# A change to a kernel

A Trainium2 kernel in Tile for eight cores. Each change is traced through the code before it is run; then its result is given, and at the end why.

## The inputs

From the reference program:

~~~python
kernel_name = 'mk_sandwich_d1_jaxref_r4_25b501'
~~~

The reference program's inputs, by name, type and shape, before any split over the cores:

~~~text
L0_attn_hidden_states: bfloat16 [16, 512, 256]
L0_attn_Wq: bfloat16 [256, 256]
L0_attn_bq: bfloat16 [256]
L0_attn_Wk: bfloat16 [256, 256]
L0_attn_bk: bfloat16 [256]
L0_attn_Wv: bfloat16 [256, 256]
L0_attn_bv: bfloat16 [256]
L0_ffn_ln_gamma: bfloat16 [256]
L0_ffn_ln_beta: bfloat16 [256]
L0_ffn_abel_w: bfloat16 [256, 256]
L0_ffn_abel_b: bfloat16 [256]
L0_ffn_moe_gate_w: bfloat16 [256, 8]
L0_ffn_moe_gate_b: bfloat16 [8]
L0_ffn_ew1: bfloat16 [8, 256, 512]
L0_ffn_eb1: bfloat16 [8, 512]
L0_ffn_ew2: bfloat16 [8, 512, 256]
L0_ffn_eb2: bfloat16 [8, 256]
L0_ffn_gens: bfloat16 [3, 256, 256]
L0_ffn_gc_w: bfloat16 [512, 1]
L0_ffn_gc_b: bfloat16 [1]
~~~

## The kernel

This version passes the check below. Parts that the changes do not touch are left out, as marked.

~~~python
import heapq
from contextlib import ExitStack
import concourse.bass as bass
import concourse.tile as tile
from concourse import mybir
BF = mybir.dt.bfloat16
F32 = mybir.dt.float32
F32R = mybir.dt.float32r
I32 = mybir.dt.int32
A = mybir.ActivationFunctionType
OP = mybir.AluOpType
PSUM = bass.MemoryType.PSUM
X = mybir.AxisListType.X
EPS = 1e-5
NSQ = 3
NT = 15
CORES = [list(range(8))]
def input_shard_spec():
    return {"L0_attn_hidden_states": (("core_a", "core_b", "hbm"), None, None)}
S177 = 177.0 ** 0.5
X3 = 2.0 / 3
X1 = X3 * (1 + S177) / 88
# ... lines 23 to 28 left out
PIECES = (((0, 0, 512, 0),),
          ((1, 0, 320, 192), (3, 0, 128, 64), (3, 320, 384, 0)),
          ((2, 192, 384, 0), (2, 0, 128, 192), (3, 384, 512, 320), (2, 384, 448, 448)))
PV = (((0, 0, 0, (0,)), (1, 2, 0, (0,)), (2, 4, 0, (0,)), (3, 6, 0, (0,))),
      ((0, 3, 0, (1,)), (1, 5, 0, (1,)), (2, 7, 1, (1, 1)), (0, 1, 0, (3,)), (2, 0, 2, (3, 0))),
      ((0, 3, 0, (2,)), (1, 0, 2, (2, 0)), (2, 1, 0, (2,)), (3, 7, 1, (2, 1)), (3, 5, 0, (3,))))
VZ = {(1, 1): 0, (2, 0): 1, (2, 1): 2, (3, 0): 3}
def kernel(tc, ins, outs):
    with ExitStack() as st:
        v = build(tc, ins, outs, st)
        with ExitStack() as fs:
            flag = ffn(v, fs, True)
        with tc.If(flag > 0):
            with ExitStack() as fs:
                ffn(v, fs, False)
def build(tc, ins, outs, st):
    nc = tc.nc
    W = {k[3:]: v for k, v in ins.items()}
# ... lines 47 to 49 left out
    cp = st.enter_context(tc.tile_pool(name="const", bufs=1))
    wp = st.enter_context(tc.tile_pool(name="work", bufs=2))
    xs = cp.tile([128, 2, 4, 256], BF, name="xs")
    wraw = cp.tile([128, 3, 2, 256], BF, name="wraw")
    def load_x(b, eng):
        eng.dma_start(out=xs[:, b, 1:4, :], in_=x[b, 64:448, :].rearrange("(t p) d -> p t d", p=128))
    def load_x0(b, eng):
        eng.dma_start(out=xs[0:64, b, 0, :], in_=x[b, 448:512, :])
        eng.dma_start(out=xs[64:128, b, 0, :], in_=x[b, 0:64, :])
    def load_w(i, n, eng):
        eng.dma_start(out=wraw[:, i], in_=W[n].rearrange("(o p) d -> p o d", p=128))
# ... lines 61 to 65 left out
    vec = cp.tile([48, 128], BF, name="vec")
# ... lines 67 to 69 left out
    bvb = cp.tile([128, 256], BF, name="bvb")
# ... lines 71 to 75 left out
    gens = cp.tile([128, 2, 256], BF, name="gens")
# ... lines 77 to 81 left out
    abw = cp.tile([128, 2, 264], BF, name="abw")
    nc.sync.dma_start(out=abw[:, :, 0:256], in_=W["ffn_abel_w"].rearrange("(k p) d -> p k d", p=128))
    nc.sync.dma_start(out=abw[:, :, 256:264], in_=W["ffn_moe_gate_w"].rearrange("(k p) d -> p k d", p=128))
    rowb = cp.tile([128, 264], BF, name="rowb")
# ... lines 86 to 88 left out
    gcb = cp.tile([128, 256], BF, name="gcb")
    nc.sync.dma_start(out=gcb[:], in_=W["ffn_gc_w"].rearrange("d o -> o d")[:, 0:256].broadcast_to([128, 256]))
    gcbias = cp.tile([128, 1], BF, name="gcbias")
    nc.sync.dma_start(out=gcbias[:], in_=W["ffn_gc_b"].rearrange("(o d) -> o d", o=1).broadcast_to([128, 1]))
    eb2 = cp.tile([8, 256], BF, name="eb2")
    nc.sync.dma_start(out=eb2[:], in_=W["ffn_eb2"][:, :])
    w1 = cp.tile([128, 8, 2, 512], BF, name="w1")
    w2 = cp.tile([128, 8, 4, 256], BF, name="w2")
# ... lines 97 to 100 left out
    zs = nc.dram_tensor("moe_zs", [NT * 128, 256], BF)
    ys = nc.dram_tensor("moe_ys", [NT * 128, 256], F32)
    ident = cp.tile([128, 128], BF, name="ident")
# ... lines 104 to 106 left out
    onesr = cp.tile([1, 128], BF, name="onesr")
    dve.memset(onesr[:], 1.0)
    dz = cp.tile([128, 512], BF, name="dz")
    dve.memset(dz[:], 0.0)
    epst = cp.tile([128, 1], F32, name="epst")
# ... lines 112 to 115 left out
    apl = ps.enter_context(tc.tile_pool(name="apl", bufs=1))
    scp = ps.enter_context(tc.tile_pool(name="scp", bufs=3, space=PSUM))
    ctp = ps.enter_context(tc.tile_pool(name="ctp", bufs=1, space=PSUM))
    gnp = ps.enter_context(tc.tile_pool(name="gnp", bufs=1, space=PSUM))
    gb = lambda n: gnp.tile([128, 512], F32, name=n, tag="genb")
    gbh = lambda n: gnp.tile([128, 1024], BF, name=n, tag="genb")
    sct = lambda n: scp.tile([128, 2, 512], F32, name=n, tag="sc")
    ctref = [ctp.tile([128, 512], F32, name="ct", tag="ct")]
    def warm(n, cols=512):
        p = sct("warm")
        for _ in range(n):
            pe.matmul(p[:, 0, 0:cols], lhsT=dz[:, 0:128], rhs=dz[:, 0:cols], start=True, stop=True)
    def warm_ct(n):
        for _ in range(n):
            pe.matmul(ctref[0][:, 272:512], lhsT=dz[:, 0:128], rhs=dz[:, 0:240], start=False, stop=True, skip_group_check=True)
    wT = apl.tile([128, 3, 2, 256], BF, name="wT")
    NP = 4
    pbuf = [apl.tile([128, 19, 64], BF, name=f"pbuf{i}") for i in range(NP)]
    va = [apl.tile([128, 4, 16, 17], BF, name=f"va{b}") for b in range(2)]
    vz = [apl.tile([128, 4, 16, 17], BF, name=f"vz{b}") for b in range(2)]
    qT = [apl.tile([128, 2, 2, 512], BF, name=f"qT{b}") for b in range(2)]
    kT = [apl.tile([128, 2, 512], BF, name=f"kT{b}") for b in range(2)]
    xn = [apl.tile([128, 4, 256], BF, name=f"xn{b}") for b in range(2)]
    xnT = [apl.tile([128, 2, 512], BF, name=f"xnT{b}") for b in range(2)]
    iota8 = cp.tile([128, 8], F32, name="iota8")
    base8 = cp.tile([128, 8], F32, name="base8")
    ones8 = cp.tile([128, 8], F32, name="ones8")
    off8 = cp.tile([128, 8], F32, name="off8")
    thr = cp.tile([128, 3], F32, name="thr")
    tri = cp.tile([128, 128], BF, name="tri")
    onesq = cp.tile([128, 128], BF, name="onesq")
    ebase = cp.tile([128, 4], F32, name="ebase")
    neghalf = cp.tile([128, 4], F32, name="neghalf")
    pool.memset(neghalf[:], -0.5)
    identx = cp.tile([128, 128], F32, name="identx")
    identf = cp.tile([128, 128], F32R, name="identf")
    qmask = cp.tile([128, 2], F32, name="qmask")
    pi = cp.tile([128, 2], mybir.dt.int32, name="pi")
# ... lines 154 to 156 left out
    def pool_setup(b):
        if b == 0:
            for t in pbuf:
                pool.memset(t[:, 0, :], 0.0)
                pool.memset(t[:, 1:19, :].rearrange("p (s c) w -> p s c w", s=2)[:, :, 8, :], 0.0)
        pool.memset(va[b][:, :, :, 16:17], 1.0)
        pool.memset(vz[b][:], 0.0)
# ... lines 164 to 179 left out
    def prow(dst, var):
        tv = wp.tile([128, 4], F32, name="rs_e")
        pool.tensor_scalar(tv[:], var, EPS, None, op0=OP.add)
        pool.tensor_tensor(dst, tv[:], neghalf[:], op=OP.pow)
    def stats(src, n, name):
        bn = wp.tile([128, 4, 6], F32, name="bn")
        mv = wp.tile([128, 4, 2], F32, name="mv_" + name)
        for t in range(n):
            dve.bn_stats(bn[:, t, :], src(t))
        for t in range(n):
            dve.bn_aggr(mv[:, t, :], bn[:, t, :])
        return mv
    def w_transposes(i, tp):
        for k in range(2):
            for o in range(2):
                pe.transpose(tp[:, (k * 2 + o) * 128:(k * 2 + o + 1) * 128], wraw[:, i, o, k * 128:(k + 1) * 128], ident[:])
    vecT = cp.tile([128, 48], F32, name="vecT")
    vecb = cp.tile([128, 2], F32, name="vecb")
# ... lines 198 to 200 left out
    def xn_apply(b, t, mv, r, eng):
        eng.tensor_scalar(xn[b][:, t, :], xs[:, b, t, :], mv[:, t, 0:1], r[:, t:t + 1], op0=OP.subtract, op1=OP.mult)
    def q_evac(b, m, par, c0, n, p):
        dve.tensor_scalar(qT[b][:, par, m, c0:c0 + n], p, vecb[:, m:m + 1], qmask[:, par:par + 1], op0=OP.add, op1=OP.mult)
    def qk_mm(b, m, i, c0, n, p):
        for k in range(2):
            pe.matmul(p, lhsT=wT[:, i, k, m * 128:(m + 1) * 128], rhs=xnT[b][:, k, c0:c0 + n], start=(k == 0), stop=(k == 1))
    def bg_qk(b, m):
        p = gb("k_ps")
        qk_mm(b, m, 1, 0, 512, p[:])
        dve.tensor_copy(kT[b][:, m, :], p[:])
        yield
        p = gb("q_ps")
        qk_mm(b, m, 0, 0, 512, p[:])
        q = wp.tile([128, 512], BF, name="qtmp")
        dve.tensor_scalar(q[:], p[:], vecb[:, m:m + 1], None, op0=OP.add)
        for par in range(2):
            dve.tensor_scalar(qT[b][:, par, m, :], q[:], qmask[:, par:par + 1], None, op0=OP.mult)
    def v_part(b, tt, p):
        for u in range(2):
            t = 2 * tt + u
            for k in range(2):
                pe.matmul(p[:, u * 256:u * 256 + 256], lhsT=xnT[b][:, k, t * 128:(t + 1) * 128], rhs=wT[:, 2, k, :],
                          start=(k == 0), stop=(k == 1))
        dve.tensor_tensor(va[b][:, 2 * tt:2 * tt + 2, :, 0:16], p.rearrange("p (t h d) -> p t h d", t=2, d=16),
                          bvb[:].rearrange("p (h d) -> p h d", d=16).unsqueeze(1).broadcast_to([128, 2, 16, 16]), op=OP.add)
        for (t, up), i in VZ.items():
            if t // 2 == tt:
                lo = 64 * up
                pool.tensor_copy(vz[b][lo:lo + 64, i], va[b][lo:lo + 64, t])
    def bg_v(b):
        for tt in range(2):
            v_part(b, tt, gb("v_ps")[:])
            yield
    ctxn = [cp.tile([128, 4, 256], F32, name=f"ctxn{b}") for b in range(2)]
    rec = [cp.tile([128, 4, 4, 4], F32, name=f"rec{b}") for b in range(2)]
# ... lines 237 to 257 left out
    def expo(u):
        act.activation(u["pb"][:, 1:19, :].rearrange("p (s c) w -> p s (c w)", s=2)[:, :, 0:512],
                       u["sc"][:], A.Exp, scale=0.25)
    def pv(u):
        b, m, par, pb = u["b"], u["m"], u["par"], u["pb"]
        if u["first"]:
            ctref[0] = ctp.tile([128, 512], F32, name="ct", tag="ct")
# ... lines 265 to 277 left out
    x2 = [cp.tile([128, 4, 256], F32, name=f"x2_{b}") for b in range(2)]
    zT = [cp.tile([128, 2, 512], BF, name=f"zT{b}") for b in range(2)]
    sc1 = [cp.tile([128, 4, 2], F32, name=f"sc1_{b}") for b in range(2)]
    WT = [cp.tile([8, 512], BF, name=f"WT{b}") for b in range(2)]
    Wd = [cp.tile([128, 4, 8], F32, name=f"Wd{b}") for b in range(2)]
    def mid(b, gb, gbh, routed):
        split = False
        mv = stats(lambda t: ctxn[b][:, t, :], 4, "ln2")
        r = wp.tile([128, 4], F32, name="r_ln2")
        prow(r[:], mv[:, :, 1])
        yield 3.4
        for t in range(4):
            if split and t > 1:
                pool.tensor_scalar(x2[b][:, t, :], ctxn[b][:, t, :], r[:, t:t + 1], None, op0=OP.mult)
                pool.tensor_tensor(x2[b][:, t, :], x2[b][:, t, :], xs[:, b, t, :], op=OP.add)
            else:
                dve.scalar_tensor_tensor(x2[b][:, t, :], ctxn[b][:, t, :], r[:, t:t + 1], xs[:, b, t, :],
                                         op0=OP.mult, op1=OP.add)
        dve.scalar_tensor_tensor(sc1[b][:, :, 1], mv[:, :, 0], -1.0, r[:], op0=OP.mult, op1=OP.mult)
        yield 2.8 if split else 1.5
        mv2 = stats(lambda t: x2[b][:, t, :], 4, "ln3")
        r2 = wp.tile([128, 4], F32, name="r2")
        v2 = wp.tile([128, 4], F32, name="v2")
# ... lines 301 to 303 left out
        z = wp.tile([128, 4, 256], BF, name="z")
        for t in range(4):
            (pool if split and t > 1 else dve).tensor_scalar(z[:, t, :], x2[b][:, t, :], mv2[:, t, 0:1], r2[:, t:t + 1],
                                                             op0=OP.subtract, op1=OP.mult)
        prow(sc1[b][:, :, 0], mv2[:, :, 1])
        yield 2.8 if split else 1.6
        tp = gbh("ztp")
        for k in range(2):
            for t in range(4):
# ... lines 313 to 315 left out
        yield 2.0
        lg = gb("lg")
        for t in range(4):
            o = lg[:, t * 8:t * 8 + 8]
            for k in range(2):
                pe.matmul(o, lhsT=zT[b][:, k, t * 128:(t + 1) * 128], rhs=abw[:, k, 256:264], start=(k == 0), stop=False)
            pe.matmul(o, lhsT=onesq[:], rhs=rowb[:, 256:264], start=False, stop=True)
        L = wp.tile([128, 4, 8], F32, name="L")
        dve.tensor_copy(L[:], lg[:, 0:32].rearrange("p (t e) -> p t e", e=8))
        mx = wp.tile([128, 4, 8], F32, name="mx")
        mi = wp.tile([128, 4, 8], mybir.dt.uint32, name="mi")
# ... lines 327 to 330 left out
        d = wp.tile([128, 4], F32, name="dd")
        dve.tensor_tensor(d[:], mx[:, :, 1], mx[:, :, 0], op=OP.subtract)
        dve.tensor_scalar(d[:], d[:], -80.0, None, op0=OP.max)
        dx = wp.tile([128, 4], F32, name="dx")
        pool.tensor_tensor(dx[:], ebase[:], d[:], op=OP.pow)
        ww = wp.tile([128, 4, 2], F32, name="ww")
        s = wp.tile([128, 4], F32, name="ds")
        pool.tensor_scalar(s[:], dx[:], 1.0, None, op0=OP.add)
        idf = wp.tile([128, 4, 2], F32, name="idf")
        dve.tensor_copy(idf[:], mi[:, :, 0:2])
        oh = wp.tile([128, 4, 2, 8], F32, name="oh")
        ohw = wp.tile([128, 4, 2, 8], F32, name="ohw")
        dve.tensor_tensor(oh[:], idf[:].unsqueeze(3).broadcast_to([128, 4, 2, 8]),
                          iota8[:].unsqueeze(1).unsqueeze(1).broadcast_to([128, 4, 2, 8]), op=OP.is_equal)
        if routed:
            yield from route(z, oh, gb)
        else:
            yield 4
        dve.reciprocal(ww[:, :, 0], s[:])
# ... lines 350 to 353 left out
        if routed:
            dve.tensor_copy(w0[:], ww[:])
    def w_transpose(b, gbh):
        wt_ps = gbh("wt_ps")
        for t in range(4):
            pe.transpose(wt_ps[0:8, t * 128:(t + 1) * 128], Wb[b][:, t, :], ident[:])
        dve.tensor_copy(WT[b][:], wt_ps[0:8, 0:512])
    Wb = [cp.tile([128, 4, 8], BF, name=f"Wb{b}") for b in range(2)]
    w0 = cp.tile([128, 4, 2], F32, name="w0")
    slot = cp.tile([128, 4, 2], I32, name="slot")
    ovexp = cp.tile([1, 8], I32, name="ovexp")
    zg = cp.tile([128, NT - 4, 256], BF, name="zg")
    onehot = cp.tile([128, 4, 4, 128], BF, name="onehot")
    iota128 = cp.tile([128, 128], BF, name="iota128")
    ztok = []
    zgT = cp.tile([128, 2, (NT + 1) * 128], BF, name="zgT")
    def route(z, oh, gb):
        M = wp.tile([128, 4, 8], BF, name="M")
# ... lines 372 to 381 left out
        r3 = rk[:, 0:32].rearrange("p (t e) -> p t e", e=8)
        bc = lambda a: a[:].unsqueeze(1).broadcast_to([128, 4, 8])
        gt = wp.tile([128, 8, 3], F32, name="gt")
        dve.tensor_tensor(gt[:], rk[:, 32:40].unsqueeze(2).broadcast_to([128, 8, 3]),
                          thr[:].unsqueeze(1).broadcast_to([128, 8, 3]), op=OP.is_gt)
        rb = wp.tile([128, 4, 8], F32, name="rb")
        ov = wp.tile([128, 8], F32, name="ov")
        dve.tensor_reduce(ov[:], gt[:], axis=X, op=OP.add)
        dve.tensor_tensor(rb[:], r3, bc(base8), op=OP.add)
        end = wp.tile([128, 8], F32, name="end")
        dve.tensor_tensor_scan(end[:], ones8[:], ov[:], 0.0, op0=OP.mult, op1=OP.add)
        dl = wp.tile([128, 8], F32, name="dl")
        dve.tensor_tensor(dl[:], end[:], ov[:], op=OP.subtract)
        dve.scalar_tensor_tensor(dl[:], dl[:], 128.0, off8[:], op0=OP.mult, op1=OP.add)
        pos = wp.tile([128, 4, 8], F32, name="pos")
        dve.scalar_tensor_tensor(pos[:], r3, 128.0, bc(dl), op0=OP.is_ge, op1=OP.mult)
        dve.tensor_tensor(pos[:], pos[:], rb[:], op=OP.add)
        ps_ = wp.tile([128, 4, 2, 8], F32, name="ps_")
        dve.tensor_tensor(ps_[:], oh[:], pos[:].unsqueeze(2).broadcast_to([128, 4, 2, 8]), op=OP.mult)
        sf = wp.tile([128, 4, 2], F32, name="sf")
# ... lines 402 to 404 left out
        for k in range(2):
            for t in range(4):
                i = pool.indirect_dma_start(out=zs[:, :], out_offset=bass.IndirectOffsetOnAxis(ap=slot[:, t, k:k + 1], axis=0),
                                            in_=z[:, t, :], in_offset=None)
                for q in prev:
                    tc.declare_no_dep(i.ins, q, reason="each token and choice has its own row")
                prev.append(i.ins.name)
        zv = zs[:, :].rearrange("(s p) d -> p s d", p=128)
# ... lines 413 to 415 left out
        rr = wp.tile([128, 4, 4], F32, name="rr")
        dve.scalar_tensor_tensor(rr[:], M[:, :, 0:4], -1000.0, r3[:, :, 0:4], op0=OP.mult, op1=OP.add)
        dve.tensor_scalar(rr[:], rr[:], 1000.0, None, op0=OP.add)
        cmp = wp.tile([1, 8, 8], F32, name="cmp")
        dve.tensor_tensor(cmp[:], end[0:1, :].unsqueeze(1).broadcast_to([1, 8, 8]),
                          iota8[0:1, :].unsqueeze(2).broadcast_to([1, 8, 8]), op=OP.is_le)
        oe = wp.tile([1, 8], F32, name="oe")
# ... lines 423 to 430 left out
    def gathered0(gb, i, eng):
        p = gb("zg0")
        for k in range(2):
            for t in range(4):
                pe.matmul(p[:, k * 256:k * 256 + 256], lhsT=ztok[0][:, t, k * 128:(k + 1) * 128],
                          rhs=onehot[:, t, 2 * i:2 * i + 2, :].rearrange("p e s -> p (e s)"), start=(t == 0), stop=(t == 3))
        for k in range(2):
            dst = zgT[:, k, 256 * i:256 * i + 256]
            if eng[k] is dve:
                dve.tensor_scalar(dst, p[:, k * 256:k * 256 + 256], gam(k), bet(k), op0=OP.mult, op1=OP.add)
            else:
                act.activation(dst, p[:, k * 256:k * 256 + 256], A.Identity, scale=gam(k), bias=bet(k))
    def gathered(gbh):
        for g in range(1, 4):
            n = min(4, NT - 4 * g)
            tp = gbh("zgtp")
            for k in range(2):
                for s in range(n):
                    pe.transpose(tp[:, k * 512 + s * 128:k * 512 + (s + 1) * 128], zg[:, 4 * g - 4 + s, k * 128:(k + 1) * 128], ident[:])
            dve.tensor_scalar(zgT[:, 0, g * 512:g * 512 + n * 128], tp[:, 0:n * 128], gam(0), bet(0), op0=OP.mult, op1=OP.add)
            act.activation(zgT[:, 1, g * 512:g * 512 + n * 128], tp[:, 512:512 + n * 128], A.Identity, scale=gam(1), bias=bet(1))
            yield 1.5
    Rx = cp.tile([128, 2, 264], BF, name="Rx")
    ex_all = cp.tile([128, 8, 260], F32R, name="ex_all")
    mine = cp.tile([128, 260], F32R, name="mine")
    chk = cp.tile([128, 4], F32, name="chk")
    onesf = cp.tile([128, 2], F32R, name="onesf")
    epl = ps.enter_context(tc.tile_pool(name="epl", bufs=1))
    et = lambda n: epl.tile([128, 512], F32R, name=n)
    k_ = lambda t: t.rearrange("p (k c) -> p k c", k=2)
    def prod(gb, lT, r):
        p = gb("ex_ps")
        lk = k_(lT) if len(lT.shape) == 2 else lT
        for m in range(2):
            for k in range(2):
                pe.matmul(p[:, m * 256:(m + 1) * 256], lhsT=lk[:, k, m * 128:(m + 1) * 128], rhs=k_(r)[:, k, :],
                          start=(k == 0), stop=(k == 1))
        return p[:]
    def check_sums(b):
        g = wp.tile([128, 64], F32, name="chk_t")
        r = rec[b][:].rearrange("p a c d -> p (a c d)")
        dve.tensor_scalar(g[:], r, 2.0 ** -80, None, op0=OP.is_ge)
        dve.scalar_tensor_tensor(g[:], r, 2.0 ** 60, g[:], op0=OP.is_le, op1=OP.mult, accum_out=chk[:, b:b + 1])
    def expm_local(NSQ, gb, gbh, et):
# ... lines 475 to 478 left out
        pool.tensor_scalar(xB[:], g2d, X1 * 2.0 ** -NSQ, None, op0=OP.mult)
        tp = gbh("gtp")
        for k in range(2):
            for o in range(2):
# ... lines 483 to 509 left out
        F, FT = [A2, xB], [A2T, U]
# ... lines 511 to 526 left out
        R = FT[NSQ % 2]
        for k in range(2):
            blk = R[:, k * 256 + k * 128:k * 256 + k * 128 + 128]
            dve.tensor_tensor(blk, blk, ident[:], op=OP.add)
        half = act.snap((act.partition_id() // 3) % 2, min_val=0, max_val=1)
        act.activation(mine[:, 0:256].unsqueeze(1), R[:].rearrange("p (k c) -> p k c", k=2)[:, bass.ds(half, 1), :], A.Copy)
        act.activation(mine[:, 256:260], chk[:], A.Copy)
        yield
        with tc.collective(replica_groups=CORES, shared_outs=[ex_all[:]], sems=1) as cc:
# ... lines 536 to 538 left out
    def expm_join(gb, et, fast):
        ET = lambda g: ex_all[:, g:g + 4:3, 0:256]
# ... lines 541 to 552 left out
        for g in (2, 1, 0):
# ... lines 554 to 558 left out
            if g:
                v = wp.tile([128, 4], F32R, name=f"jv{g}")
                dve.tensor_copy(v[:], p[:, 0:4])
            else:
                pv_ = p[:, 0:4].rearrange("p (k a) -> p k a", a=2)[:, :, 0:1]
                dve.tensor_copy(Rx[:, :, 256:257], pv_)
                dve.tensor_tensor(Rx[:, :, 257:258], pv_, Rx[:, :, 256:257], op=OP.subtract)
            yield
            if g:
                p = prod(gb, ET(g - 1), E2[:] if g == 2 else G[:])
                if g == 2:
                    dve.tensor_copy(G[:], p)
                else:
                    dve.tensor_copy(Rx[:, :, 0:256], k_(p))
                yield
    hgb = cp.tile([128, 1], F32, name="hgb")
    pool.tensor_scalar(hgb[:], gcbias[:], 0.5, None, op0=OP.mult)
    gcf = cp.tile([128, 4], F32R, name="gcf")
    bad = cp.tile([2, 1], I32, name="bad")
    def judge(gb):
# ... lines 579 to 581 left out
        n = cp.tile([2, 8, 2], F32, name="judge_n")
        q = cp.tile([2, 8, 1], F32, name="judge_q")
        s = cp.tile([2, 2], F32, name="judge_s")
# ... lines 585 to 593 left out
    man = ExitStack()
    man.enter_context(tc.manual_schedule(engines={mybir.EngineType.PE, mybir.EngineType.Activation, mybir.EngineType.DVE}))
    mv = stats(lambda t: xs[:, 0, (t + 1) % 4, :], 4, "ln1")
    rt = wp.tile([128, 4], F32, name="rs_t")
    r = wp.tile([128, 4], F32, name="r_ln1")
    act.activation(rt[:], mv[:, :, 1], A.Ln, bias=epst[:])
    act.activation(r[:], rt[:], A.Exp, scale=-0.5)
    def w_t(i):
        p = sct("wt")[:, 0, 0:256].bitcast(BF)
        w_transposes(i, p)
        act.activation(wT[:, i].rearrange("p k d -> p (k d)"), p, A.Copy)
    warm(9)
    w_t(0)
# ... lines 607 to 609 left out
    for i, t in enumerate((1, 2, 3, 0)):
        dve.tensor_scalar(xn[0][:, t, :], xs[:, 0, t, :], mv[:, i, 0:1], r[:, i:i + 1], op0=OP.subtract, op1=OP.mult)
        for k in range(2):
            pe.transpose(tpv[:, k, t * 128:(t + 1) * 128], xn[0][:, t, k * 128:(k + 1) * 128], ident[:])
    vt = gbh("vt")
    pe.transpose(vt[:, 0:8], vec[0:8, :], ident[0:8, 0:8])
    dve.tensor_copy(xnT[0][:, 0, :], tpv[:, 0, :])
    act.activation(xnT[0][:, 1, :], tpv[:, 1, :], A.Copy)
    dve.tensor_copy(vecb[:], vt[:, 4:6])
    w_t(2)
    pq = sct("qk0")
    qk_mm(0, 0, 1, 0, 512, pq[:, 0, :])
    act.activation(kT[0][:, 0, :], pq[:, 0, :], A.Copy)
    qk_mm(0, 0, 0, 0, 512, pq[:, 1, :])
    for par in range(2):
        q_evac(0, 0, par, 0, 512, pq[:, 1, :])
    wg = gb("warm")
    for _ in range(4):
        pe.matmul(wg[:], lhsT=dz[:, 0:128], rhs=dz[:], start=True, stop=True)
    scores(units[0:2])
    def bg_front1():
        mv = stats(lambda t: xs[:, 1, t, :], 4, "ln1")
        r = wp.tile([128, 4], F32, name="r_ln1")
        prow(r[:], mv[:, :, 1])
# ... lines 634 to 636 left out
        yield 3
        tp = gbh("tp")
        for k in range(2):
            for t in range(4):
# ... lines 641 to 643 left out
    seq = [0]
    now = [0]
    def task(t, gap, gen):
        heapq.heappush(heap, (t, seq[0], gap, gen))
        seq[0] += 1
    def fill(until):
        n = 0
        while heap and heap[0][0] < until:
            t, _, gap, gen = heapq.heappop(heap)
            now[0] = t
            d = next(gen, "end")
            if d != "end":
                n += 1
                task(t + (d or gap), gap, gen)
        return n
    NS = len(units) // 2
    ex, mid0 = expm_local(NSQ, gb, gbh, et), mid(0, gb, gbh, True)
    fr, qk01, qk10, v1, qk11 = bg_front1(), bg_qk(0, 1), bg_qk(1, 0), bg_v(1), bg_qk(1, 1)
    v0 = bg_v(0)
# ... lines 663 to 667 left out
    for p in range(NS + 1):
# ... lines 669 to 671 left out
        if p:
            pv(units[2 * p - 2])
            pv(units[2 * p - 1])
            if p in (13, NS):
                check_sums(p // NS)
        for i, g in enumerate(plan.get(p, (None, None))):
            if g is not None:
                next(g, None)
            if i:
                warm_ct(nwarm.get(p, 1))
            if i == 0 and p + 1 < NS:
                scores(units[2 * p + 2:2 * p + 4])
    for g in (fr, qk01, qk10, v0, v1, qk11):
        for _ in g:
            pass
    act.preload_act_table_set("gelu_and_others")
    next(ex)
    man.close()
    ps.close()
    return locals()
def attend_guarded(v, b, gb, gbh):
    tc, nc, dve, act, pe, pool = (v[n] for n in ("tc", "nc", "dve", "act", "pe", "pool"))
    xs, wraw, vecT, bvb, ident, ctxn = (v[n] for n in ("xs", "wraw", "vecT", "bvb", "ident", "ctxn"))
    with tc.tile_pool(name="gp", bufs=2) as sp:
        mask = sp.tile([128, 4, 512], BF, name="mask", bufs=1)
        blocks = (7, 0, 1, 2, 3, 4, 5, 6)
        dve.memset(mask[:], 0.0)
        for i, q in enumerate(blocks):
            for j, k in enumerate(blocks):
                if not (q in (0, 7) or k in (0, 7) or abs(q - k) < 2):
                    dve.memset(mask[64 * (i % 2):64 * (i % 2) + 64, i // 2, 64 * j:64 * j + 64], -1e30)
        bq = sp.tile([128, 4], F32, name="bq", bufs=1)
        vq = sp.tile([4, 4, 32], BF, name="vq", bufs=1)
        dve.memset(vq[:], 0.0)
        nc.sync.dma_start(out=vq[:, :, 0:16], in_=v["W"]["attn_bq"].rearrange("(m j d) -> m j d", m=4, j=4))
        tp = gbh("g_tp")
        pe.transpose(tp[:, 0:4], vq[:].rearrange("m j d -> m (j d)"), ident[0:4, 0:4])
        dve.tensor_copy(bq[:], tp[:, 0:4])
        wqk = sp.tile([128, 2, 2, 16, 32], BF, name="wqk", bufs=1)
        wv = sp.tile([128, 2, 256], BF, name="wv", bufs=1)
        pool.memset(wqk[:], 0.0)
        for i in range(3):
            tp = gbh("g_tp")
            for k in range(2):
                for o in range(2):
                    pe.transpose(tp[:, (k * 2 + o) * 128:(k * 2 + o + 1) * 128], wraw[:, i, o, k * 128:(k + 1) * 128], ident[:])
            if i < 2:
                dve.tensor_copy(wqk[:, i, :, :, 0:16], tp[:, 0:512].rearrange("p (k h d) -> p k h d", k=2, d=16))
            else:
                dve.tensor_copy(wv[:], tp[:, 0:512].rearrange("p (k d) -> p k d", k=2))
        mv = v["stats"](lambda t: xs[:, b, t, :], 4, "ln1")
        r = sp.tile([128, 4], F32, name="g_r")
        v["prow"](r[:], mv[:, :, 1])
        xn = sp.tile([128, 4, 256], BF, name="g_xn", bufs=1)
        xnT = sp.tile([128, 2, 512], BF, name="g_xnT", bufs=1)
        tp = gbh("g_tp")
        for t in range(4):
            dve.tensor_scalar(xn[:, t, :], xs[:, b, t, :], mv[:, t, 0:1], r[:, t:t + 1], op0=OP.subtract, op1=OP.mult)
# ... lines 730 to 732 left out
        va = sp.tile([128, 4, 256], BF, name="g_va", bufs=1)
# ... lines 734 to 738 left out
        for m in range(4):
            qk = sp.tile([128, 2, 512], BF, name="g_qk")
            for i in range(2):
# ... lines 742 to 745 left out
                if i == 0:
                    dve.tensor_scalar(qk[:, 0], p[:], bq[:, m:m + 1], None, op0=OP.add)
                else:
                    dve.tensor_copy(qk[:, 1], p[:])
            for j in range(4):
                h = 4 * m + j
                for t in range(4):
# ... lines 753 to 755 left out
                    s = sp.tile([128, 512], F32, name="g_sc")
                    dve.scalar_tensor_tensor(s[:], p[:], 0.25, mask[:, t, :], op0=OP.mult, op1=OP.add)
                    mx = sp.tile([128, 3], F32, name="g_mx")
                    dve.tensor_reduce(mx[:, 0:1], s[:], axis=X, op=OP.max)
                    dve.tensor_scalar(mx[:, 1:2], mx[:, 0:1], -1.0, None, op0=OP.mult)
                    e = sp.tile([128, 512], BF, name="g_e")
                    act.activation(e[:], s[:], A.Exp, bias=mx[:, 1:2], accum_out=mx[:, 2:3])
                    dve.reciprocal(mx[:, 2:3], mx[:, 2:3])
                    tp = gbh("g_tp")
                    for k in range(4):
                        pe.transpose(tp[:, k * 128:(k + 1) * 128], e[:, k * 128:(k + 1) * 128], ident[:])
                    eT = sp.tile([128, 512], BF, name="g_eT")
# ... lines 768 to 773 left out
def ffn(v, st, fast):
    tc, nc, cp = v["tc"], v["nc"], v["cp"]
    dve, act, pe, pool = v["dve"], v["act"], v["pe"], v["pool"]
    zT, abw, rowb, gcb, hgb = (v[n] for n in ("zT", "abw", "rowb", "gcb", "hgb"))
    w1, w2, eb2, WT, Wd, Rx, x2, sc1, ident, eb1T, out = (
        v[n] for n in ("w1", "w2", "eb2", "WT", "Wd", "Rx", "x2", "sc1", "ident", "eb1T", "out"))
    gps = st.enter_context(tc.tile_pool(name="gps", bufs=2, space=PSUM, reuse_waits="tile"))
    hps = st.enter_context(tc.tile_pool(name="hps", bufs=4, space=PSUM, reuse_waits="tile"))
    yps = st.enter_context(tc.tile_pool(name="yps", bufs=2, space=PSUM, reuse_waits="tile"))
    gb = lambda n: gps.tile([128, 512], F32, name=n, tag="genb")
    gbh = lambda n: gps.tile([128, 1024], BF, name=n, tag="genb")
    if not fast:
        for b in range(2):
            attend_guarded(v, b, gb, gbh)
        with tc.tile_pool(name="gepl", bufs=1) as ep:
            for _ in v["expm_local"](12, gb, gbh, lambda n: ep.tile([128, 512], F32R, name=n)):
                pass
    hp = st.enter_context(tc.tile_pool(name="hp", bufs=2, reuse_waits="tile"))
    fp = st.enter_context(tc.tile_pool(name="fp", bufs=1, reuse_waits="tile"))
    ab = [fp.tile([128, 4, 256], F32, name=f"ab{b}") for b in range(2)]
    mixb = [fp.tile([128, 4, 256], F32, name=f"mixb{b}") for b in range(2)]
    gla = [fp.tile([128, 4], F32, name=f"gla{b}") for b in range(2)]
    acc = [fp.tile([128, 4, 256], F32, name=f"acc{b}") for b in range(2)]
    accb = [fp.tile([128, 4, 256], BF, name=f"accb{b}") for b in range(2)]
    fin = [fp.tile([128, 4, 256], BF, name=f"fin{b}") for b in range(2)]
    hpt = lambda n: v["zg"][:, 4 * (n == "jG"):4 * (n == "jG") + 4, :].rearrange("p a b -> p (a b)").bitcast(F32R)
    ovexp, zgT, slot, ys, w0 = (v[n] for n in ("ovexp", "zgT", "slot", "ys", "w0"))
    def new_h():
        return hp.tile([128, 4, 256], BF, name="h", bufs=4)
    def dense1(hf, e, d, h):
        b, c0 = hf // 2, 256 * (hf % 2)
        p = hps.tile([128, 2, 256], F32, name="h_ps", tag="h")
        for c in range(2):
            for k in range(2):
                o = (2 * d + c) * 128
                pe.matmul(p[:, c, :], lhsT=w1[:, e, k, o:o + 128], rhs=zT[b][:, k, c0:c0 + 256],
                          start=(k == 0), stop=(k == 1))
        for c in range(2):
            act.activation(h[:, 2 * d + c, :], p[:, c, :], A.Gelu, bias=eb1T(e, 2 * d + c))
    def dense2(hf, e, u, h, ref):
        b = hf // 2
        apart = hf == 3 and e == 7
        if u == 0 or apart:
            ref[:] = [yps.tile([128, 2, 256], F32, name="y_ps", tag="y")]
        p = ref[0]
        for c in range(4):
            pe.matmul(p[:, u, :], lhsT=h[:, c, u * 128:(u + 1) * 128], rhs=w2[:, e, c, :], start=(c == 0), stop=(c == 3))
        for w in ((u,) if apart else range(2) if u else ()):
            t = 2 * (hf % 2) + w
            dst = acc[b] if e < 7 else accb[b]
            dve.scalar_tensor_tensor(dst[:, t, :], p[:, w, :], Wd[b][:, t, e:e + 1], acc[b][:, t, :], op0=OP.mult, op1=OP.add)
    exps = None if not fast else list(range(8)) + list(nc.values_load_multi_w_load_instructions(
        ovexp[0:1, 0:NT - 8], engines=[mybir.EngineType.PE, mybir.EngineType.Activation], min_val=0, max_val=7,
        skip_runtime_bounds_check_because="clamped to 7 when written, a count is not negative")[1])
    def sparse1(j, u, h):
        e = exps[j]
        p = hps.tile([128, 4, 128], F32, name="h_ps", tag="h")
        for c in range(4):
            for k in range(2):
                w = w1[:, e, k, c * 128:(c + 1) * 128] if j < 8 else w1[:, bass.ds(e, 1), k, c * 128:(c + 1) * 128]
                pe.matmul(p[:, c, :], lhsT=w, rhs=zgT[:, k, j * 128:(j + 1) * 128], start=(k == 0), stop=(k == 1))
        for c in range(4):
            bias = eb1T(e, c) if j < 8 else v["vecT"][:, bass.ds(e * 4 + (10 + c), 1)]
            act.activation(h[:, c, u * 128:u * 128 + 128], p[:, c, :], A.Gelu, bias=bias)
    def sparse2(i, u, h, ref):
        j, n = 2 * i + u, min(2, NT - 2 * i)
        if u == 0:
            ref[:] = [yps.tile([128, 2, 256], F32, name="y_ps", tag="y")]
        p = ref[0]
        for c in range(4):
            w = w2[:, j, c, :] if j < 8 else w2[:, bass.ds(exps[j], 1), c, :]
            pe.matmul(p[:, u, :], lhsT=h[:, c, u * 128:u * 128 + 128], rhs=w, start=(c == 0), stop=(c == 3))
        if u == n - 1:
            y = hp.tile([128, 2, 256], F32, name="ysb", bufs=3)
            dve.tensor_copy(y[:, 0:n, :], p[:, 0:n, :])
            nc.sync.dma_start(out=ys[256 * i:256 * i + 128 * n, :].rearrange("(u p) d -> p u d", p=128), in_=y[:, 0:n, :])
    def first_parts(hf, i, h):
        if hf >= 0:
            return [lambda d=d: dense1(hf, i, d, h) for d in range(2)]
        return [lambda u=u: sparse1(2 * i + u, u, h) for u in range(min(2, NT - 2 * i))]
    def second_parts(hf, i, h):
        ref = []
        if hf >= 0:
            return [lambda u=u: dense2(hf, i, u, h, ref) for u in range(2)]
        return [lambda u=u: sparse2(i, u, h, ref) for u in range(min(2, NT - 2 * i))]
    def bias2(hf):
        b, t0 = hf // 2, 2 * (hf % 2)
        q = gb("eb2_ps")
        for u in range(2):
            t = t0 + u
            pe.matmul(q[:, u * 256:u * 256 + 256], lhsT=WT[b][:, t * 128:(t + 1) * 128], rhs=eb2[:], start=True, stop=True)
        act.activation(acc[b][:, t0:t0 + 2, :].rearrange("p t d -> p (t d)"), q[:], A.Copy)
    def combine():
        ygs = []
        for t in range(4):
            for k in range(2):
                yg = hp.tile([128, 256], F32, name="yg", bufs=8)
                pool.indirect_dma_start(out=yg[:], out_offset=None, in_=ys[:, :],
                                        in_offset=bass.IndirectOffsetOnAxis(ap=slot[:, t, k:k + 1], axis=0))
                ygs.append(yg)
        yield 1
        v["w_transpose"](0, gbh)
        yield 1.5
        for hf in range(2):
            bias2(hf)
            yield 1.5
        yield 5.5
        for hf in range(2):
            for t in (2 * hf, 2 * hf + 1):
                for k in range(2):
                    dve.scalar_tensor_tensor((accb if k else acc)[0][:, t, :], ygs[2 * t + k][:], w0[:, t, k:k + 1],
                                             acc[0][:, t, :], op0=OP.mult, op1=OP.add)
                yield 0.8
            task(now[0] + 0.5, 0, finals(hf))
            yield 3.5
    def abel(b, t):
        p = gb("ab_ps")
        for k in range(2):
            pe.matmul(p[:, 0:256], lhsT=zT[b][:, k, t * 128:(t + 1) * 128], rhs=abw[:, k, 0:256], start=(k == 0), stop=False)
        pe.matmul(p[:, 0:256], lhsT=v["onesq"][:], rhs=rowb[:, 0:256], start=False, stop=True)
        act.activation(ab[b][:, t, :], p[:, 0:256], A.Gelu)
    def gate_abel(b, t):
        junk = hp.tile([128, 256], F32, name="junk")
        dve.scalar_tensor_tensor(junk[:], ab[b][:, t, :], 0.5, gcb[:], op0=OP.mult, op1=OP.mult, accum_out=gla[b][:, t:t + 1])
        dve.tensor_tensor(gla[b][:, t:t + 1], gla[b][:, t:t + 1], hgb[:], op=OP.add)
        m = mixb[b][:, t, :]
        pool.tensor_scalar(m, x2[b][:, t, :], sc1[b][:, t, 0:1], None, op0=OP.mult)
        pool.tensor_tensor(m, m, ab[b][:, t, :], op=OP.add)
    def final(b, t):
        tp = gbh("mT_ps")
        for k in range(2):
            pe.transpose(tp[:, k * 128:(k + 1) * 128], accb[b][:, t, k * 128:(k + 1) * 128], ident[:])
        mT = hp.tile([128, 256], BF, name="mT")
        act.activation(mT[:], tp[:, 0:256], A.Copy)
        yield
        p = gb("r_ps")
        for k in range(2):
            pe.matmul(p[:, 0:258], lhsT=mT[:, k * 128:(k + 1) * 128], rhs=Rx[:, k, 0:258], start=(k == 0), stop=(k == 1))
        th = hp.tile([128, 1], F32, name="th")
        gb_ = hp.tile([128, 1], F32, name="gbias")
        dve.scalar_tensor_tensor(gb_[:], p[:, 257:258], 0.5, gla[b][:, t:t + 1], op0=OP.mult, op1=OP.add)
        act.activation(th[:], p[:, 256:257], A.Tanh, bias=gb_[:], scale=0.5)
        d = hp.tile([128, 256], F32, name="dmix")
        dve.tensor_tensor(d[:], p[:, 0:256], ab[b][:, t, :], op=OP.subtract)
        yield
        gate = hp.tile([128, 1], F32, name="gate")
        dve.tensor_scalar(gate[:], th[:], 0.5, 0.5, op0=OP.mult, op1=OP.add)
        o = hp.tile([128, 256], F32, name="omix")
        dve.scalar_tensor_tensor(o[:], d[:], gate[:], mixb[b][:, t, :], op0=OP.mult, op1=OP.add)
        bn = hp.tile([128, 6], F32, name="bnf")
        mv = hp.tile([128, 2], F32, name="mvf")
        dve.bn_stats(bn[:], o[:])
        dve.bn_aggr(mv[:], bn[:])
        r3 = hp.tile([128, 2], F32, name="r3")
        pool.tensor_scalar(r3[:, 0:1], mv[:, 1:2], EPS, None, op0=OP.add)
        pool.tensor_tensor(r3[:, 0:1], r3[:, 0:1], v["neghalf"][:, 0:1], op=OP.pow)
        pool.tensor_tensor(r3[:, 1:2], mv[:, 0:1], r3[:, 0:1], op=OP.mult)
        pool.tensor_tensor(r3[:, 1:2], sc1[b][:, t, 1:2], r3[:, 1:2], op=OP.subtract)
        yield
        o2 = hp.tile([128, 256], F32, name="o2")
        act.activation(o2[:], o[:], A.Identity, scale=r3[:, 0:1], bias=r3[:, 1:2])
        yield
        (dve if b and t > 1 else pool).tensor_tensor(fin[b][:, t, :], o2[:], x2[b][:, t, :], op=OP.add)
    all_out = [fp.tile([128, 8, 512], BF, name=f"all_out{i}") for i in range(3)]
    all_out += [fp.tile([128, 8, 256], BF, name=f"all_out{i}") for i in range(3, 5)]
    gather = []
    def open_gather():
        gather.append(st.enter_context(tc.collective(replica_groups=CORES, shared_outs=[a[:] for a in all_out], sems=5)))
        yield
    def send(i):
        b, t0, n = ((0, 0, 2), (0, 2, 2), (1, 0, 2), (1, 2, 1), (1, 3, 1))[i]
        cc = gather[0]
        every = all_out[i]
        cc.remote_dma_broadcast_einops(every[:], fin[b][:, t0:t0 + n, :].rearrange("p t d -> p (t d)"), remote_sem=cc.sems[i],
                                       repeat="R p f -> S p R f")
        cc.wait_inc(cc.sems[i], 16, acquire=[every[:]])
        ev = every[:].rearrange("p r (t d) -> p r t d", t=n)
        ov = out.rearrange("(r b) s d -> b s r d", b=2)[b]
        for u in range(n):
            t = t0 + u
            if t == 0:
                nc.sync.dma_start(out=ov[448:512], in_=ev[0:64, :, 0, :])
                nc.sync.dma_start(out=ov[0:64], in_=ev[64:128, :, 0, :])
            else:
                nc.sync.dma_start(out=ov[64 + 128 * (t - 1):64 + 128 * t], in_=ev[:, :, u, :])
    GAPS = (0.9, 0.9, 2.0, 0.8, 0)
    busy = [0]
    def finals(hf):
        b, t0 = hf // 2, 2 * (hf % 2)
        g = [final(b, t0), final(b, t0 + 1)]
        while busy[0]:
            yield 0.4
        busy[0] = 1
        for w in GAPS:
            for q in g:
                next(q, None)
            yield w
        busy[0] = 0
        send(hf)
    def last_finals(u):
        g = final(1, 2 + u)
        while busy[0]:
            yield 0.4
        for w in GAPS:
            next(g, None)
            yield w
        send(3 + u)
    def mid1_():
        yield from v["mid"](1, gb, gbh, False)
        yield 1
        v["w_transpose"](1, gbh)
        yield 1.5
        bias2(2)
        yield 1.5
        bias2(3)
    mid1 = mid1_()
    def abels(b):
        for t in range(4):
            abel(b, t)
            yield 1
            gate_abel(b, t)
            yield 0.4
    def gates(b):
        for t in range(4):
            gate_abel(b, t)
            yield
    heap, task, fill, now = v["heap"], v["task"], v["fill"], v["now"]
    heap.clear()
    if not fast:
        for b in range(2):
            for _ in v["mid"](b, gb, gbh, False):
                pass
            v["w_transpose"](b, gbh)
            for _ in abels(b):
                pass
        for g in (v["expm_join"](gb, hpt, False), open_gather()):
            for _ in g:
                pass
        for hf in range(4):
            bias2(hf)
            for e in range(8):
                h = new_h()
                for f in first_parts(hf, e, h) + second_parts(hf, e, h):
                    f()
            for u in range(2 if hf == 3 else 1):
                for _ in last_finals(u) if hf == 3 else finals(hf):
                    pass
        return
    st.enter_context(tc.manual_schedule(engines={mybir.EngineType.Pool, mybir.EngineType.PE, mybir.EngineType.Activation,
                                                 mybir.EngineType.DVE}))
    zgs, ex, mid0 = v["gathered"](gbh), v["ex"], v["mid0"]
    def exs():
        yield from ex
        g = v["expm_join"](gb, hpt, True)
        yield JOIN
        yield from g
    v["gathered0"](gb, 0, (dve, dve))
    v["gathered0"](gb, 1, (dve, act))
    hs = [(-1, i) for i in range(8)] + [(hf, e) for hf in range(2, 4) for e in range(8)]
    SF, JOIN = 2.2, 12
    now[0] = 0
    pend = []
    task(0.1, 1, mid1)
    task(0.2, 1, iter_pieces([lambda: [None for _ in mid0], lambda: abel(0, 0), lambda: abel(0, 1), lambda: next(zgs),
                              lambda: abel(0, 2), lambda: abel(0, 3)]))
    task(5.2, 2 * SF, zgs)
    task(3.5, 1.5, exs())
    task(14, 1, open_gather())
    task(7, 1.2, gates(0))
    task(20, 0.5, abels(1))
    def run(t, parts):
        for n, f in enumerate(parts):
            f()
            fill(t + SF * (n + 1) / len(parts))
    flag = None
    for i, (hf, e) in enumerate(hs):
        h = new_h()
        parts = first_parts(hf, e, h)
        if len(pend) > 1:
            q = pend.pop(0)
            two = second_parts(*q)
            parts = [x for pr in zip(parts, two) for x in pr] + parts[len(two):] + two[len(parts):]
        else:
            q = None
        run(i * SF, parts)
        pend.append((hf, e, h))
        if q and q[1] == 7:
            task((i + 1) * SF + 1, 1, combine() if q[0] < 0 else finals(q[0]))
        if i == 17:
            flag = nc.values_load(v["bad"][0:1, 0:1], min_val=0, max_val=24)
    n = len(hs)
    for q in pend:
        if q[1] < 7:
            run(n * SF, second_parts(*q))
            n += 1
    for u, f in enumerate(second_parts(*pend[-1])):
        f()
        task(n * SF + 0.5 + 0.6 * u, 1, last_finals(u))
        fill(n * SF + 1)
        n += 0.5
    fill(1e9)
    return flag
def iter_pieces(fs):
    for f in fs:
        f()
        yield 0.9
~~~

## The check

Each version is built for the chip and then run in the instruction-level simulator with its race detector on. The run must end, and the outputs must be finite and agree with the reference within bounds. A version can fail by a data race, a semaphore race, a deadlock, NaN or inf, wrong values, a read of memory that it has not written, or a refusal by the build. The simulator fills memory that was never written with NaN and refuses most reads of bytes that still belong to an earlier tile. Tile gives a tile its slot at its first write; tiles of one tag take their slots in the order in which the code first writes them, while other ready work may be reordered; a deadlock over slots is found when the kernel is built. The race detector takes semaphore waits and drains, with what follows from them, as order. Queue order serves between TensorE's matmuls and transposes, except in the row-tile case below; on another engine it does not order a compute instruction's write after an earlier compute instruction's read, whatever the distance. It also counts as data races, when nothing orders them, two engines on one PSUM bank and 32-partition quadrant, reads included; two matmuls from different row tiles of one tiling mode into one bank and quadrant; and two Pool instructions in which different Q7 cores both read or both write the same 16 partitions, the cores being counted from each operand's start partition. A wait on an engine's compute instruction covers its earlier compute instructions. Most reads of SBUF or PSUM bytes last written under another tensor's name are refused, padding included.

## Change 1, to the kernel above

~~~diff
--- before.py
+++ after.py
@@ -777,11 +777,15 @@
     zT, abw, rowb, gcb, hgb = (v[n] for n in ("zT", "abw", "rowb", "gcb", "hgb"))
     w1, w2, eb2, WT, Wd, Rx, x2, sc1, ident, eb1T, out = (
         v[n] for n in ("w1", "w2", "eb2", "WT", "Wd", "Rx", "x2", "sc1", "ident", "eb1T", "out"))
-    gps = st.enter_context(tc.tile_pool(name="gps", bufs=2, space=PSUM, reuse_waits="tile"))
-    hps = st.enter_context(tc.tile_pool(name="hps", bufs=4, space=PSUM, reuse_waits="tile"))
-    yps = st.enter_context(tc.tile_pool(name="yps", bufs=2, space=PSUM, reuse_waits="tile"))
-    gb = lambda n: gps.tile([128, 512], F32, name=n, tag="genb")
-    gbh = lambda n: gps.tile([128, 1024], BF, name=n, tag="genb")
+    gps = st.enter_context(tc.tile_pool(name="gps", bufs=1, space=PSUM, reuse_waits="tile"))
+    hps = st.enter_context(tc.tile_pool(name="hps", bufs=1, space=PSUM, reuse_waits="tile"))
+    yps = st.enter_context(tc.tile_pool(name="yps", bufs=1, space=PSUM, reuse_waits="tile"))
+    turn = {}
+    def tag(n, size):
+        turn[n] = (turn.get(n, -1) + 1) % size
+        return f"{n}{turn[n]}"
+    gb = lambda n: gps.tile([128, 512], F32, name=n, tag=tag("g", 2))
+    gbh = lambda n: gps.tile([128, 1024], BF, name=n, tag=tag("g", 2))
     if not fast:
         for b in range(2):
             attend_guarded(v, b, gb, gbh)
@@ -802,7 +806,7 @@
         return hp.tile([128, 4, 256], BF, name="h", bufs=4)
     def dense1(hf, e, d, h):
         b, c0 = hf // 2, 256 * (hf % 2)
-        p = hps.tile([128, 2, 256], F32, name="h_ps", tag="h")
+        p = hps.tile([128, 2, 256], F32, name="h_ps", tag=tag("h", 4))
         for c in range(2):
             for k in range(2):
                 o = (2 * d + c) * 128
@@ -814,7 +818,7 @@
         b = hf // 2
         apart = hf == 3 and e == 7
         if u == 0 or apart:
-            ref[:] = [yps.tile([128, 2, 256], F32, name="y_ps", tag="y")]
+            ref[:] = [yps.tile([128, 2, 256], F32, name="y_ps", tag=tag("y", 2))]
         p = ref[0]
         for c in range(4):
             pe.matmul(p[:, u, :], lhsT=h[:, c, u * 128:(u + 1) * 128], rhs=w2[:, e, c, :], start=(c == 0), stop=(c == 3))
@@ -827,7 +831,7 @@
         skip_runtime_bounds_check_because="clamped to 7 when written, a count is not negative")[1])
     def sparse1(j, u, h):
         e = exps[j]
-        p = hps.tile([128, 4, 128], F32, name="h_ps", tag="h")
+        p = hps.tile([128, 4, 128], F32, name="h_ps", tag=tag("h", 4))
         for c in range(4):
             for k in range(2):
                 w = w1[:, e, k, c * 128:(c + 1) * 128] if j < 8 else w1[:, bass.ds(e, 1), k, c * 128:(c + 1) * 128]
@@ -838,7 +842,7 @@
     def sparse2(i, u, h, ref):
         j, n = 2 * i + u, min(2, NT - 2 * i)
         if u == 0:
-            ref[:] = [yps.tile([128, 2, 256], F32, name="y_ps", tag="y")]
+            ref[:] = [yps.tile([128, 2, 256], F32, name="y_ps", tag=tag("y", 2))]
         p = ref[0]
         for c in range(4):
             w = w2[:, j, c, :] if j < 8 else w2[:, bass.ds(exps[j], 1), c, :]
@@ -884,8 +888,9 @@
                     dve.scalar_tensor_tensor((accb if k else acc)[0][:, t, :], ygs[2 * t + k][:], w0[:, t, k:k + 1],
                                              acc[0][:, t, :], op0=OP.mult, op1=OP.add)
                 yield 0.8
-            task(now[0] + 0.5, 0, finals(hf))
-            yield 3.5
+            yield 1.5
+            finals(hf)
+            yield 3
     def abel(b, t):
         p = gb("ab_ps")
         for k in range(2):
@@ -899,23 +904,32 @@
         m = mixb[b][:, t, :]
         pool.tensor_scalar(m, x2[b][:, t, :], sc1[b][:, t, 0:1], None, op0=OP.mult)
         pool.tensor_tensor(m, m, ab[b][:, t, :], op=OP.add)
-    def final(b, t):
+    busy = [0]
+    LOOSE, TIGHT = (1.5, 1.0, 1.0, 1.0, 2.4, 1.2, 0.9), (0.7, 0.4, 0.4, 0.4, 1.5, 0.6, 0.4)
+    def final(b, t, g, done):
         tp = gbh("mT_ps")
         for k in range(2):
             pe.transpose(tp[:, k * 128:(k + 1) * 128], accb[b][:, t, k * 128:(k + 1) * 128], ident[:])
         mT = hp.tile([128, 256], BF, name="mT")
         act.activation(mT[:], tp[:, 0:256], A.Copy)
-        yield
+        yield g[0]
+        while busy[0]:
+            yield 0.3
+        busy[0] = 1
         p = gb("r_ps")
         for k in range(2):
             pe.matmul(p[:, 0:258], lhsT=mT[:, k * 128:(k + 1) * 128], rhs=Rx[:, k, 0:258], start=(k == 0), stop=(k == 1))
-        th = hp.tile([128, 1], F32, name="th")
-        gb_ = hp.tile([128, 1], F32, name="gbias")
-        dve.scalar_tensor_tensor(gb_[:], p[:, 257:258], 0.5, gla[b][:, t:t + 1], op0=OP.mult, op1=OP.add)
-        act.activation(th[:], p[:, 256:257], A.Tanh, bias=gb_[:], scale=0.5)
+        yield g[1]
+        lg = hp.tile([128, 2], F32, name="glog")
+        dve.scalar_tensor_tensor(lg[:, 0:1], p[:, 257:258], 0.5, gla[b][:, t:t + 1], op0=OP.mult, op1=OP.add)
+        dve.scalar_tensor_tensor(lg[:, 1:2], p[:, 256:257], 0.5, lg[:, 0:1], op0=OP.mult, op1=OP.add)
         d = hp.tile([128, 256], F32, name="dmix")
         dve.tensor_tensor(d[:], p[:, 0:256], ab[b][:, t, :], op=OP.subtract)
-        yield
+        busy[0] = 0
+        yield g[2]
+        th = hp.tile([128, 1], F32, name="th")
+        act.activation(th[:], lg[:, 1:2], A.Tanh)
+        yield g[3]
         gate = hp.tile([128, 1], F32, name="gate")
         dve.tensor_scalar(gate[:], th[:], 0.5, 0.5, op0=OP.mult, op1=OP.add)
         o = hp.tile([128, 256], F32, name="omix")
@@ -929,11 +943,13 @@
         pool.tensor_tensor(r3[:, 0:1], r3[:, 0:1], v["neghalf"][:, 0:1], op=OP.pow)
         pool.tensor_tensor(r3[:, 1:2], mv[:, 0:1], r3[:, 0:1], op=OP.mult)
         pool.tensor_tensor(r3[:, 1:2], sc1[b][:, t, 1:2], r3[:, 1:2], op=OP.subtract)
-        yield
+        yield g[4]
         o2 = hp.tile([128, 256], F32, name="o2")
         act.activation(o2[:], o[:], A.Identity, scale=r3[:, 0:1], bias=r3[:, 1:2])
-        yield
+        yield g[5]
         (dve if b and t > 1 else pool).tensor_tensor(fin[b][:, t, :], o2[:], x2[b][:, t, :], op=OP.add)
+        yield g[6]
+        done()
     all_out = [fp.tile([128, 8, 512], BF, name=f"all_out{i}") for i in range(3)]
     all_out += [fp.tile([128, 8, 256], BF, name=f"all_out{i}") for i in range(3, 5)]
     gather = []
@@ -956,28 +972,12 @@
                 nc.sync.dma_start(out=ov[0:64], in_=ev[64:128, :, 0, :])
             else:
                 nc.sync.dma_start(out=ov[64 + 128 * (t - 1):64 + 128 * t], in_=ev[:, :, u, :])
-    GAPS = (0.9, 0.9, 2.0, 0.8, 0)
-    busy = [0]
     def finals(hf):
         b, t0 = hf // 2, 2 * (hf % 2)
-        g = [final(b, t0), final(b, t0 + 1)]
-        while busy[0]:
-            yield 0.4
-        busy[0] = 1
-        for w in GAPS:
-            for q in g:
-                next(q, None)
-            yield w
-        busy[0] = 0
-        send(hf)
+        task(now[0], 0, final(b, t0, LOOSE, lambda: None))
+        task(now[0] + 2.6, 0, final(b, t0 + 1, LOOSE, lambda: send(hf)))
     def last_finals(u):
-        g = final(1, 2 + u)
-        while busy[0]:
-            yield 0.4
-        for w in GAPS:
-            next(g, None)
-            yield w
-        send(3 + u)
+        return final(1, 2 + u, TIGHT, lambda: send(3 + u))
     def mid1_():
         yield from v["mid"](1, gb, gbh, False)
         yield 1
@@ -1015,9 +1015,12 @@
                 h = new_h()
                 for f in first_parts(hf, e, h) + second_parts(hf, e, h):
                     f()
-            for u in range(2 if hf == 3 else 1):
-                for _ in last_finals(u) if hf == 3 else finals(hf):
-                    pass
+            if hf == 3:
+                for u in range(2):
+                    task(now[0], 0, last_finals(u))
+            else:
+                finals(hf)
+            fill(1e9)
         return
     st.enter_context(tc.manual_schedule(engines={mybir.EngineType.Pool, mybir.EngineType.PE, mybir.EngineType.Activation,
                                                  mybir.EngineType.DVE}))
@@ -1030,7 +1033,7 @@
     v["gathered0"](gb, 0, (dve, dve))
     v["gathered0"](gb, 1, (dve, act))
     hs = [(-1, i) for i in range(8)] + [(hf, e) for hf in range(2, 4) for e in range(8)]
-    SF, JOIN = 2.2, 12
+    SF, JOIN = 2.5, 13
     now[0] = 0
     pend = []
     task(0.1, 1, mid1)
@@ -1038,9 +1041,9 @@
                               lambda: abel(0, 2), lambda: abel(0, 3)]))
     task(5.2, 2 * SF, zgs)
     task(3.5, 1.5, exs())
-    task(14, 1, open_gather())
-    task(7, 1.2, gates(0))
-    task(20, 0.5, abels(1))
+    task(16, 1, open_gather())
+    task(9, 1.2, gates(0))
+    task(23, 0.5, abels(1))
     def run(t, parts):
         for n, f in enumerate(parts):
             f()
@@ -1058,7 +1061,7 @@
         run(i * SF, parts)
         pend.append((hf, e, h))
         if q and q[1] == 7:
-            task((i + 1) * SF + 1, 1, combine() if q[0] < 0 else finals(q[0]))
+            task((i + 1) * SF + 1.5, 1, combine() if q[0] < 0 else later(finals, q[0]))
         if i == 17:
             flag = nc.values_load(v["bad"][0:1, 0:1], min_val=0, max_val=24)
     n = len(hs)
@@ -1077,3 +1080,6 @@
     for f in fs:
         f()
         yield 0.9
+def later(f, *a):
+    f(*a)
+    yield
~~~

### Trace

**Step 1, the hunks in order.**
- Pools: `gps`, `hps`, `yps` go to `bufs=1`. `tag(n, size)` deals tags g0–g1, h0–h3, y0–y1 in call order. `gb` and `gbh` share the turn of "g".
- `dense1`, `dense2`, `sparse1`, `sparse2`: only the tag changes.
- `combine`: `finals(hf)` becomes a plain call that pushes two tasks, between `yield 1.5` and `yield 3`.
- `final`: now takes `g, done`; a busy section surrounds `r_ps`; a new `yield g[1]` lies between the `r_ps` matmuls and their DVE readers; new tile `glog`; Tanh reads SBUF instead of PSUM.
- `finals`, `last_finals`: separate tasks per t; `send` is called from `done`.
- Guarded path: tasks, then `fill(1e9)`.
- Plan numbers: SF 2.5, JOIN 13, task times 16, 9, 23; finals of half 2 enter through `later`.

**Step 2, PSUM space.** g: 2 tags, h: 4, y: 2, each one 2 KiB bank per partition. That is 8 banks, the whole of PSUM as the Trainium skill gives it. `[128, 1024]` BF is 2048 bytes and `[128, 2, 256]` F32 is 2048 bytes. Space closes.

**Step 3, the new operands of `final`.** `lg[:, 0:1]` is written by DVE from `p[:, 257:258]` (PSUM, the only PSUM tensor input) and `gla`. `lg[:, 1:2]` is then written from `p[:, 256:257]` and `lg[:, 0:1]`. Tanh of 0.5·p256 + 0.5·p257 + gla is the old value. Each byte is written before it is read, and the operands are legal. This closes.

**Step 4, does `send` follow both `fin` writes?** For a pair, the first task starts 2.6 before the second. For `send` to come early, the first would have to lose more than 2.6 in `while busy[0]`. The section lasts `g[1]` = 1.0 for LOOSE. The times below show a loss of 0.9 for the first task of half 1, so the order in the pair holds there.

**Step 5, can a "g" tag come round while `r_ps` is still unread in program order?** Formerly `r_ps` was written and read with no yield between. Now the matmuls stand before `yield g[1]` and the readers `lg`, `d` after it. `busy` excludes other `r_ps` tiles, but `tp = gbh("mT_ps")` is taken before the busy test. Two such tiles inside one window would put the second on the tag of the open `r_ps`. The plan times must be run.

Loop index i pops `hs[i-2]`. `q[1] == 7` first holds at i = 9, so `combine` starts at 10·2.5 + 1.5 = 26.5. Its resumptions are 27.5 (w_transpose), 29 and 30.5 (bias2), 32, 37.5 (t=0), 38.3 (t=1), 39.1, 40.6 (`finals(0)`), 43.6 (t=2), 44.4 (t=3), 45.2, 46.7 (`finals(1)`).

At i = 17, `later(finals, 2)` is put at 18·2.5 + 1.5 = 46.5.

Half 0: A has mT at 40.6, r at 42.1, readers at 43.1. B has mT at 43.2, r at 44.7, readers at 45.7. No other "g" tile falls inside, as `abels(1)` runs from 23 to about 28.6. Half 0 closes.

**Step 6, halves 2 and 1 together.** Call half 2's tasks E (46.5) and F (49.1), and half 1's C (46.7) and D (49.3).
- E: mT 46.5; r at 48.0 sets busy; readers at 49.0 clear it.
- C: mT 46.7; at 48.2 busy, so it retries at 48.5, 48.8, 49.1, where it takes busy and writes `r_ps`. Its readers come at 50.1.
- F: mT at 49.1. D: mT at 49.3.

Whether C precedes F at 49.1 depends on rounding. In [32, 64) the spacing is u = 2^-47. The number 0.8 is 112589990684262.4 u, so each `yield 0.8` loses 0.4 u; four of them up to 46.7 give −1.6 u, the other additions being exact. The number 0.3 is 42221246506598.4 u, so each retry loses another 0.4 u. C therefore stands at 49.1 − 2.8 u. F is 46.5 + 2.6 rounded to the grid: 0.1 is 14073748835532.8 u, giving 49.1 + 0.2 u. C is popped first.

The "g" order is then C's `r_ps` on tag X, F's mT on the other tag, D's mT on tag X again. D's tile needs the slot of C's `r_ps`, whose readers are not yet issued.

**Step 7, does that wait close a cycle?** It would be harmless if DVE could reach C's readers without anything PE issues after D's transposes. At i = 19, t = 47.5 and there are four parts: `dense1` d=0, `dense2` u=0, `dense1` d=1, `dense2` u=1, with fills to 48.125, 48.75, 49.375 and 50.0. C at 49.1, F at 49.1 and D at 49.3 all run in the fill to 49.375. Then the fourth part is issued, `dense2(3, 1, 1, ...)`. C's readers at 50.1 miss the fill to 50.0; they come at i = 20 in the fill to 50.625.

So the PE order is: C's r matmuls, F's transposes, D's transposes, then `pe.matmul(p[:, u, :], ...)` with u = 1. The DVE order is: `dve.scalar_tensor_tensor(dst[:, t, :], p[:, w, :], ...)` for w = 0, 1 of that part, then C's `lg` and `d`.

D's transposes wait for X to be released, which needs C's `lg` and `d`. Those stand behind the w = 1 accumulation on DVE. That one reads `p[:, 1, :]` from matmuls behind D's transposes on PE. The cycle is complete.

**Step 8, could another order break it?** `tc.manual_schedule` names PE and DVE, so they keep the code's order here. With one slot per tag, D's tile cannot take the other bank; F's mT holds that one anyway, until ACT reads it. The cycle does not depend on execution times, only on the plan's numbers.

**Step 9, the remaining places.** `open_gather` at 16 precedes every `send`. In the guarded path a LOOSE pair has readers at 2.5 before the next mT at 2.6, and `fill(1e9)` drains the heap. The last finals use 0.4 windows after all dense work. `expm_join` is partly left out; its start at 3.5 + 13 and its 1.5 gaps put it well before 42.1 as far as printed.

**Step 10, weighing.** Operands, space and the send order hold. The new yield inside the life of `r_ps`, met by two `mT_ps` tiles near 49.1–49.3 and by a `dense2` before 50.1, makes a closed wait between PE and DVE over slot X. It is fixed by the code order, so the build should be expected to find a deadlock over slots before anything runs.

Verdict before the run: it deadlocks (chance of passing: 6 in 100).

### Result

The version deadlocked.

~~~text
concourse.bass_interp.DeadlockException: Deadlock detected!
Tile mT_ps_2708 (needed by I-2709, InstMatmult from kernel.py::912) is waiting for a slot of tag 'g1' of pool 'gps' (bufs=1); all of that tag's slots are held by r_ps_2700.
If the tiles on a line above must be live at the same time, raise bufs= for their tag or give some of them another tag.
Core 0, ins I-2710, InstMatmult from kernel.py::912 deadlocked waiting for instruction I-2709, InstMatmult from kernel.py::912 to start in instruction I-2710
Core 0, ins I-2712, InstActivation from kernel.py::914 deadlocked waiting for instruction I-2709, InstMatmult from kernel.py::912 to complete in instruction I-2712
Core 0, ins I-2712, InstActivation from kernel.py::914 deadlocked waiting for instruction I-2710, InstMatmult from kernel.py::912 to complete in instruction I-2712
Core 0, ins I-2713, InstMatmult from kernel.py::824 deadlocked waiting for instruction I-2710, InstMatmult from kernel.py::912 to start in instruction I-2713
Core 0, ins I-2714, InstMatmult from kernel.py::824 deadlocked waiting for instruction I-2713, InstMatmult from kernel.py::824 to start in instruction I-2714
Core 0, ins I-2715, InstMatmult from kernel.py::824 deadlocked waiting for instruction I-2714, InstMatmult from kernel.py::824 to start in instruction I-2715
Core 0, ins I-2717, InstTensorScalarPtr from kernel.py::828 deadlocked waiting for instruction I-2716, InstMatmult from kernel.py::824 to complete in instruction I-2717
Core 0, ins I-2718, InstTensorScalarPtr from kernel.py::828 deadlocked waiting for instruction I-2716, InstMatmult from kernel.py::824 to complete in instruction I-2718
Core 0, ins I-2718, InstTensorScalarPtr from kernel.py::828 deadlocked waiting for instruction
~~~

## Trying a fix

Steps 6 and 7 found it: `mT_ps_2708` is D's tile, `r_ps_2700` is C's on 'g1', and I-2709 is D's first transpose; I-2717 and I-2718 are the accumulations ahead of C's readers. The busy section must also cover `mT_ps`, leaving the new yields in place.

~~~diff
--- before.py
+++ after.py
@@ -908,4 +908,7 @@
     LOOSE, TIGHT = (1.5, 1.0, 1.0, 1.0, 2.4, 1.2, 0.9), (0.7, 0.4, 0.4, 0.4, 1.5, 0.6, 0.4)
     def final(b, t, g, done):
+        while busy[0]:
+            yield 0.3
+        busy[0] = 1
         tp = gbh("mT_ps")
         for k in range(2):
@@ -914,7 +917,4 @@
         act.activation(mT[:], tp[:, 0:256], A.Copy)
         yield g[0]
-        while busy[0]:
-            yield 0.3
-        busy[0] = 1
         p = gb("r_ps")
         for k in range(2):
~~~

No second `mT_ps` can be taken before the open `r_ps` has its readers. LOOSE sections last 2.5, below the 2.6 between pair members. After E come C near 49.1, D near 51.7 and F near 54.2 or 54.5, so each pair still sends in order. `omix` lives 2.4, so two slots serve. The main risk is a left-out "g" tile after 42.1, or another fault that the deadlock hid; both look smaller than the fault cured. Chance of passing: 83 in 100.

The patched version passed the check.

The run confirms the cure; the patched version was not run on a chip. It gives up more overlap than needed: one `mT_ps` beside an open `r_ps` would take the other tag, and the section now also spans `g[0]`, 2.5 in place of 1.0 for LOOSE. The order E, C, D, F is recounted from the plan, not shown. `abel` and `bias2` still take "g" tiles without asking `busy`; only the plan's times keep them out.

## Why change 1 failed

With one slot per tag, and PE and the readers' engine kept in code order by a manual schedule, a PSUM tile may be taken only when the reads that free its slot's last tile can be reached on their engine without anything that PE issues from the new tile's first write on. `manual_schedule` keeps PE and DVE in code order, and `turn` deals the two tags without looking at open tiles. Before change 1 no yield parted the `r_ps` matmuls from their readers.

On a chip. The build stops while the instructions are being ordered, so no program exists and nothing reaches a chip.

The trace in hindsight. The forecast of the trace was right. Step 5 raised the question and step 7 decided it. Recounted: i = 17 gives 18·2.5 + 1.5 = 46.5; `combine` reaches 46.7; the fills at i = 19 end at 48.125, 48.75, 49.375 and 50.0.

The result bears out the rounding tie of step 6. Between the number of the held `r_ps` and that of the blocked `mT_ps` there is room for two matmuls and one whole `mT_ps` group, and `dense2` begins right after the blocked group, as the order C, F, D predicts. Had F come before C, D would have taken the other tag. Step 9's word on `expm_join` rests on left-out lines, as it says; the patched version's pass shows no fault there for its own plan.

To carry over. When a yield is put between a PSUM tile's matmuls and its readers under a manual schedule, run the plan's times and count the tiles of the same rotating tags taken in that window. Then check whether the readers stand behind work that follows the blocked tile.
